# A change to a kernel

A Trainium2 kernel in raw Bass for eight cores. Each change is traced through the code before it is run; then its result is given, and at the end why.

## The inputs

From the reference program:

~~~python
kernel_name = 'mk_seq_preln_d1_jaxref_1024_02a35d'
def setup_inputs(seed: int = 0):
    np.random.seed(seed)
    _w = jnp.asarray
    def _L0_attn_setup():
        import jax, jax.numpy as jnp
        import numpy as np
        import math
        D_KEY = 64
        D_VALUE = 64
        NUM_HEADS = 16
        D_MODEL = D_VALUE * NUM_HEADS
        key = jax.random.key(seed)
        ks = jax.random.split(key, 5)
        B, N = (2, 2048)
        s = 1.0 / math.sqrt(D_MODEL)
        return {'x': jax.random.normal(ks[0], (B, N, D_MODEL), dtype=jnp.float32), 'Wq': jax.random.normal(ks[1], (D_MODEL, D_KEY * NUM_HEADS), dtype=jnp.float32) * s, 'Wk': jax.random.normal(ks[2], (D_MODEL, D_KEY * NUM_HEADS), dtype=jnp.float32) * s, 'Wv': jax.random.normal(ks[3], (D_MODEL, D_MODEL), dtype=jnp.float32) * s, 'Wp': jax.random.normal(ks[4], (D_MODEL, D_MODEL), dtype=jnp.float32) * s}
    _L0_attn_in = _L0_attn_setup()
    def _L0_ffn_setup():
        import jax, jax.numpy as jnp
        import numpy as np
        D_MODEL = 1024
        key = jax.random.key(seed)
        k_x, k_w, k_a1, k_a2 = jax.random.split(key, 4)
        x = jax.random.normal(k_x, (4, 2048, D_MODEL), dtype=jnp.float32)
        weight = jax.random.normal(k_w, (D_MODEL, D_MODEL), dtype=jnp.float32) * 0.02
        aux_weight1 = jax.random.normal(k_a1, (D_MODEL, D_MODEL), dtype=jnp.float32) * 0.02
        aux_weight2 = jax.random.normal(k_a2, (D_MODEL, D_MODEL), dtype=jnp.float32) * 0.02
        bias = jnp.zeros((D_MODEL,), dtype=jnp.float32)
        return {'x': x, 'weight': weight, 'aux_weight1': aux_weight1, 'aux_weight2': aux_weight2, 'bias': bias}
    _L0_ffn_in = _L0_ffn_setup()
    _d = {
        "L0_attn_x": _L0_attn_in["x"],
        "L0_attn_Wq": _L0_attn_in["Wq"],
        "L0_attn_Wk": _L0_attn_in["Wk"],
        "L0_attn_Wv": _L0_attn_in["Wv"],
        "L0_attn_Wp": _L0_attn_in["Wp"],
        "L0_ffn_weight": _L0_ffn_in["weight"],
        "L0_ffn_aux_weight1": _L0_ffn_in["aux_weight1"],
        "L0_ffn_aux_weight2": _L0_ffn_in["aux_weight2"],
        "L0_ffn_bias": _L0_ffn_in["bias"],
    }
    _x0 = _d["L0_attn_x"]
    _d["L0_attn_x"] = jax.random.normal(jax.random.fold_in(jax.random.key(seed), 1), (8, 2048, 1024), dtype=_x0.dtype)
    del _x0
    return _d
~~~

## The kernel

This version passes the check below. Lines that stand in the diff are not repeated here, as marked.

~~~python
import contextlib
from collections import deque
import numpy as np
import ml_dtypes
import concourse.bass as bass
import concourse.mybir as mybir
from concourse.bass_utils import run_bass_kernel_spmd
F32 = mybir.dt.float32
BF16 = mybir.dt.bfloat16
AF = mybir.ActivationFunctionType
ALU = mybir.AluOpType
AX = mybir.AxisListType
N = 2048
D = 1024
NT = N // 128
NK = D // 128
NP = 8
EPS = 1e-5
VW = 66
QC = 256
# ... lines 21 to 26 stand in the diff
NQT = QC // 128
NPV = (NQT + 1) // 2
NFILL = 8 - 2 * NSLOT - NPV
class Sem:
    def __init__(self, handle, step):
        self.h = handle
        self.step = step
        self.n = 0
    def inc(self, instr):
        instr.then_inc(self.h, self.step)
        self.n += self.step
        return (self, self.n)
def build_program():
    nc = bass.Bass("TRN2", target_bir_lowering=False)
    x_d = nc.dram_tensor("x", [N, D], F32, kind="ExternalInput").ap()
    wqkv_d = nc.dram_tensor("wqkv", [3, NP, 128, NK * 128], F32, kind="ExternalInput").ap()
    big_d = {}
    for wn in ("w1t", "w2", "w3", "wp"):
        big_d[wn] = nc.dram_tensor(wn, [128, NK * D], F32, kind="ExternalInput").ap()
    bias_d = nc.dram_tensor("bias", [1, D], F32, kind="ExternalInput").ap()
    identb_d = nc.dram_tensor("identb", [128, 128], BF16, kind="ExternalInput").ap()
    identf_d = nc.dram_tensor("identf", [128, 128], F32, kind="ExternalInput").ap()
    out_d = nc.dram_tensor("out", [N, D], F32, kind="ExternalOutput").ap()
    ctx = contextlib.ExitStack()
    E = ctx.enter_context
    with ctx:
        def sb(name, cols, dt):
            return E(nc.sbuf_tensor(name, [128, cols], dt))
        S = sb("S", NK * N, BF16)
        aoT = sb("aoT", NP * N, BF16)
        qT = [sb(f"qT{i}", N, BF16) for i in range(2)]
        kT = [sb(f"kT{i}", N, BF16) for i in range(2)]
        v = [sb(f"v{i}", NT * 2 * VW, BF16) for i in range(2)]
        P = [sb(f"P{i}", 1024, BF16) for i in range(NPB)]
        wsl = [[sb(f"w{n}{i}", NK * 128, BF16) for i in range(2)] for n in "qkv"]
        bufA = sb("bufA", NK * D, BF16)
# ... lines 63 to 71 stand in the diff
        sixteenth = sb("sixteenth", 128, F32)
        biasb = sb("biasb", D, F32)
        mhalf = sb("mhalf", 1, F32)
        st6 = [sb(f"st6_{i}", 12, F32) for i in range(4)]
        mv = sb("mv", 2 * NT, F32)
        ve = sb("ve", NT, F32)
# ... lines 78 to 83 stand in the diff
        nm2 = sb("nm2", NT, F32)
        gm = sb("gm", 2, F32)
        g2 = sb("g2", 1, F32)
        cb = [sb(f"cb{i}", 1, F32) for i in range(2)]
        rc = [sb(f"rc{i}", 2 * NQT, F32) for i in range(2)]
        S_k = S[:].rearrange("p (k n) -> p k n", k=NK)
        ao_k = aoT[:].rearrange("p (k n) -> p k n", k=NP)
        A_k = bufA[:].rearrange("p (k n) -> p k n", k=NK)
        B_k = bufB[:].rearrange("p (k n) -> p k n", k=NK)
        C_k = bufC[:].rearrange("p (k n) -> p k n", k=NK)
        wsl_k = [[w[:].rearrange("p (k n) -> p k n", k=NK) for w in ws] for ws in wsl]
        v_h = [t[:].rearrange("p (g c) -> p g c", c=VW) for t in v]
        aoT_f = aoT[:].bitcast(F32)
        bufC_f = bufC[:].bitcast(F32)
        x_tile = [aoT_f[:, D * t:D * (t + 1)] for t in range(8)]
        x_tile += [xs[:, D * t:D * (t + 1)] for t in range(6)]
        x_tile += [bufC_f[:, D * t:D * (t + 1)] for t in range(2)]
        S_f = S[:].bitcast(F32)
        xn2T = [S[:, 1024 * i:1024 * (i + 1)].rearrange("p (k n) -> p k n", k=NK) for i in range(3)]
        th = [S_f[:, 2048 + 1024 * i:2048 + 1024 * (i + 1)] for i in range(3)]
        sc = [E(nc.psum_tensor(f"sc{i}", [128, 1024], F32)) for i in range(NSLOT)]
        pv = [E(nc.psum_tensor(f"pv{i}", [128, 512], F32)) for i in range(NPV)]
        fl = [E(nc.psum_tensor(f"fl{i}", [128, 512], F32)) for i in range(NFILL)]
        bank = []
        for t in sc:
            bank += [t[:, 0:512], t[:, 512:1024]]
        PV0 = len(bank)
        bank += [t[:] for t in pv]
        FL0 = len(bank)
        bank += [t[:] for t in fl]
        bank_b = [b.bitcast(BF16) for b in bank]
        bank_free = [None] * 8
        TE, VE, SE, SP, GP = nc.tensor, nc.vector, nc.scalar, nc.sync, nc.gpsimd
        def esem(name):
            return Sem(E(nc.semaphore(name)), 1)
        def dsem(name):
# ... lines 120 to 125 stand in the diff
        d_B = [dsem(f"d_B{i}") for i in range(4)]
        d_C = [dsem(f"d_C{i}") for i in range(4)]
        d_o = [dsem(f"d_o{i}") for i in range(3)]
        waited = {}
        def need(eng, *tokens):
            for tok in tokens:
                if tok is None:
                    continue
                sem, n = tok
# ... lines 135 to 140 stand in the diff
        x_in = [(d_x[t], 16) for t in range(NT)]
        def load_slice(n, p):
            return d_w[n][p % 2].inc(GP.dma_start(wsl[n][p % 2][:], wqkv_d[n, p]))
# ... lines 144 to 154 stand in the diff
        for i in range(2):
            gp_ones = s_gp.inc(GP.memset(v[i][:], 1.0))
        def load_big(dst, sems, wn, after):
            need(GP, *after)
            got = []
            for i in range(4):
                got.append(sems[i].inc(GP.dma_start(dst[:, 2048 * i:2048 * (i + 1)],
                                                    big_d[wn][:, 2048 * i:2048 * (i + 1)])))
            return got
        ring = {"banks": list(range(8)), "i": 0}
        def next_bank():
            b = ring["banks"][ring["i"] % len(ring["banks"])]
            ring["i"] += 1
            need(TE, bank_free[b])
            return b
# ... lines 170 to 195 stand in the diff
            for j in range(4):
                t = 4 * g + j
                for k in range(NK):
# ... lines 199 to 239 stand in the diff
            for k in range(NK):
# ... lines 241 to 252 stand in the diff
            for k in range(NK):
# ... lines 254 to 265 stand in the diff
        iters = [(p, c, u) for p in range(NP) for c in range(NCQ) for u in range(NU)]
        def emit_qk(t):
# ... lines 268 to 274 stand in the diff
                for h in range(2):
                    ins = TE.matmul(sc[s][:, 512 * h + QC * i:512 * h + QC * (i + 1)],
                                    kT[p % 2][64 * h:64 * (h + 1), 128 * m:128 * (m + 1)],
                                    qT[p % 2][64 * h:64 * (h + 1), QC * c:QC * (c + 1)],
                                    start=True, stop=True, tile_position=(64 * h, 0),
                                    skip_group_check=True)
            qk_mm[t] = s_te.inc(ins)
            qk_done[p] = qk_mm[t]
        def emit_exp(t):
            p, c, u = iters[t]
            s = t % NSLOT
            need(SE, qk_mm[t], cb_in[p], pv_mm.get(t - NPB))
            exp_in[t] = s_se.inc(SE.activation(P[t % NPB][:], sc[s][:], AF.Exp,
                                               bias=cb[p % 2][:], scale=0.125))
            bank_free[2 * s] = bank_free[2 * s + 1] = exp_done[p] = exp_in[t]
        def emit_pv(t):
# ... lines 291 to 351 stand in the diff
            b = next_bank()
            need(TE, *fold["wp_in"], aoT_in[(NP - 1, (128 * t) // QC)])
# ... lines 354 to 359 stand in the diff
            wp_add[(t, fh)] = bank_free[b] = s_ve.inc(VE.tensor_add(xh, xh, bank[b]))
# ... lines 361 to 572 stand in the diff
    return nc
_NC_CACHE = {}
def _get_nc():
    if "nc" not in _NC_CACHE:
        _NC_CACHE["nc"] = build_program()
    return _NC_CACHE["nc"]
def _rows(w):
    w = np.asarray(w, dtype=np.float32)
    return np.ascontiguousarray(w.reshape(NK, 128, -1).transpose(1, 0, 2).reshape(128, -1))
def _slices(w):
    w = np.asarray(w, dtype=np.float32)
    return w.reshape(NK, 128, NP, 128).transpose(2, 1, 0, 3).reshape(NP, 128, NK * 128)
def kernel(L0_attn_x, L0_attn_Wq, L0_attn_Wk, L0_attn_Wv, L0_attn_Wp,
           L0_ffn_weight, L0_ffn_aux_weight1, L0_ffn_aux_weight2, L0_ffn_bias):
    x = np.ascontiguousarray(np.asarray(L0_attn_x, dtype=np.float32))
    shared = {
        "wqkv": np.ascontiguousarray(np.stack([_slices(L0_attn_Wq), _slices(L0_attn_Wk), _slices(L0_attn_Wv)])),
        "wp": _rows(L0_attn_Wp),
        "w1t": _rows(np.asarray(L0_ffn_weight, dtype=np.float32).T),
        "w2": _rows(L0_ffn_aux_weight1),
        "w3": _rows(L0_ffn_aux_weight2),
        "bias": np.ascontiguousarray(np.asarray(L0_ffn_bias, dtype=np.float32).reshape(1, D)),
        "identb": np.eye(128, dtype=ml_dtypes.bfloat16),
        "identf": np.eye(128, dtype=np.float32),
    }
    nc = _get_nc()
    in_maps = [{"x": np.ascontiguousarray(x[b]), **shared} for b in range(8)]
    res = run_bass_kernel_spmd(nc, in_maps, core_ids=list(range(8)))
    return np.stack([r["out"] for r in res.results], axis=0)
~~~

## The check

Each version is built for the chip and then run in the instruction-level simulator with its race detector on. The run must end, and the outputs must be finite and agree with the reference within bounds. A version can fail by a data race, a semaphore race, a deadlock, NaN or inf, wrong values, a read of memory that it has not written, or a refusal by the build. The simulator fills memory that was never written with NaN and refuses most reads of bytes that still belong to an earlier tile.

## Change 1, to the kernel above

~~~diff
--- before.py
+++ after.py
@@ -21,6 +21,7 @@
 NSLOT = 3
 BATCH = 2
 NPB = 4
+NXN = 4
 NCQ = N // QC
 MPI = 1024 // (2 * QC)
 NU = NT // MPI
@@ -63,9 +64,9 @@
         bufB = sb("bufB", NK * D, BF16)
         bufC = sb("bufC", NK * D, BF16)
         xs = sb("xs", 6 * D, F32)
-        xn = [sb(f"xn{i}", D, BF16) for i in range(3)]
+        xn = [sb(f"xn{i}", D, BF16) for i in range(NXN)]
         ao = [sb(f"ao{i}", QC, BF16) for i in range(2)]
-        sq = sb("sq", N, BF16)
+        sq = [sb(f"sq{i}", N, BF16) for i in range(2)]
         identb = sb("identb_sb", 128, BF16)
         identf = sb("identf_sb", 128, F32)
         onesb = sb("onesb", 1, BF16)
@@ -78,6 +79,7 @@
         rs = sb("rs", NT, F32)
         rs1 = sb("rs1", NT, F32)
         nm = sb("nm", NT, F32)
+        bm = sb("bm", NT, F32)
         mv2 = sb("mv2", 2 * NT, F32)
         ve2 = sb("ve2", NT, F32)
         rs2 = sb("rs2", NT, F32)
@@ -120,6 +122,7 @@
             return Sem(E(nc.semaphore(name)), 16)
         s_te, s_ve, s_se, s_gp = esem("s_te"), esem("s_ve"), esem("s_se"), esem("s_gp")
         d_c = dsem("d_c")
+        d_b = dsem("d_b")
         d_x = [dsem(f"d_x{t}") for t in range(NT)]
         d_w = [[dsem(f"d_w{n}{i}") for i in range(2)] for n in "qkv"]
         d_A = [dsem(f"d_A{i}") for i in range(4)]
@@ -135,6 +138,8 @@
                 if waited.get((eng, sem), 0) < n:
                     eng.wait_ge(sem.h, n)
                     waited[(eng, sem)] = n
+        d_c.inc(SP.dma_start(identb[:], identb_d))
+        const_in = d_c.inc(SP.dma_start(identf[:], identf_d))
         for t in range(NT):
             x_rows = x_d[128 * t:128 * (t + 1), :]
             d_x[t].inc(SP.dma_start(x_tile[t], x_rows))
@@ -144,11 +149,6 @@
         w_in = {}
         for n in (1, 0, 2):
             w_in[(n, 0)] = load_slice(n, 0)
-        GP.dma_start(identb[:], identb_d).then_inc(d_c.h, 16)
-        GP.dma_start(identf[:], identf_d).then_inc(d_c.h, 16)
-        GP.dma_start(biasb[:], bias_d.partition_broadcast(128)).then_inc(d_c.h, 16)
-        d_c.n = 48
-        const_in = (d_c, 48)
         GP.memset(mhalf[:], -0.5)
         GP.memset(sixteenth[:], -1.0 / 16.0)
         GP.memset(onesb[:], 1.0)
@@ -170,26 +170,45 @@
         S_in = [None] * 4
         k_in, q_in, v_in = {}, {}, {}
         proj_mm = {}
-        def unit_k(p, g):
-            b = next_bank()
-            need(TE, w_in[(1, p)], S_in[g])
+        sq_in = {}
+        g_mm = {}
+        def proj_mms(n, p, g, b):
+            need(TE, w_in[(n, p)], S_in[g])
             for k in range(NK):
-                ins = TE.matmul(bank[b], wsl_k[1][p % 2][:, k, :], S_k[:, k, 512 * g:512 * (g + 1)],
+                ins = TE.matmul(bank[b], wsl_k[n][p % 2][:, k, :], S_k[:, k, 512 * g:512 * (g + 1)],
                                 start=(k == 0), stop=(k == NK - 1))
-            mm = proj_mm[(1, p)] = s_te.inc(ins)
-            need(VE, mm, qk_done.get(p - 2), sq_done.get((1, p - 2)))
+                if k < NK - 1:
+                    yield 1
+            proj_mm[(n, p)] = s_te.inc(ins)
+        def square(n, src, p, g, got):
+            need(VE, got, g_mm.get((n, p - 1)))
+            cols = slice(512 * g, 512 * (g + 1))
+            sq_in[(n, p, g)] = s_ve.inc(VE.tensor_mul(sq[n][:, cols], src[p % 2][:, cols], src[p % 2][:, cols]))
+        def evict_k(p, g, b, mm):
+            need(VE, mm, qk_done.get(p - 2))
             k_in[(p, g)] = bank_free[b] = s_ve.inc(
                 VE.tensor_copy(kT[p % 2][:, 512 * g:512 * (g + 1)], bank[b]))
+            square(1, kT, p, g, k_in[(p, g)])
+        def evict_q(p, g, b, mm, eng=None):
+            if eng is SE:
+                need(SE, mm)
+                q_in[(p, g)] = bank_free[b] = s_se.inc(
+                    SE.copy(qT[p % 2][:, 512 * g:512 * (g + 1)], bank[b]))
+            else:
+                need(VE, mm, qk_done.get(p - 2))
+                q_in[(p, g)] = bank_free[b] = s_ve.inc(
+                    VE.tensor_copy(qT[p % 2][:, 512 * g:512 * (g + 1)], bank[b]))
+            square(0, qT, p, g, q_in[(p, g)])
+        def unit_k(p, g):
+            b = next_bank()
+            yield from proj_mms(1, p, g, b)
+            evict_k(p, g, b, proj_mm[(1, p)])
+            yield 1
         def unit_q(p, g):
             b = next_bank()
-            need(TE, w_in[(0, p)], S_in[g])
-            for k in range(NK):
-                ins = TE.matmul(bank[b], wsl_k[0][p % 2][:, k, :], S_k[:, k, 512 * g:512 * (g + 1)],
-                                start=(k == 0), stop=(k == NK - 1))
-            mm = proj_mm[(0, p)] = s_te.inc(ins)
-            need(VE, mm, qk_done.get(p - 2), sq_done.get((0, p - 2)))
-            q_in[(p, g)] = bank_free[b] = s_ve.inc(
-                VE.tensor_copy(qT[p % 2][:, 512 * g:512 * (g + 1)], bank[b]))
+            yield from proj_mms(0, p, g, b)
+            evict_q(p, g, b, proj_mm[(0, p)])
+            yield 1
         def unit_v(p, g):
             b = next_bank()
             need(TE, w_in[(2, p)], S_in[g])
@@ -199,41 +218,47 @@
                     ins = TE.matmul(bank[b][:, 128 * j:128 * (j + 1)], S_k[:, k, 128 * t:128 * (t + 1)],
                                     wsl_k[2][p % 2][:, k, :], start=(k == 0), stop=(k == NK - 1),
                                     skip_group_check=True)
+                    if (j, k) != (3, NK - 1):
+                        yield 0.25
             mm = proj_mm[(2, p)] = s_te.inc(ins)
             need(VE, mm, pv_done.get(p - 2), gp_ones)
             v_in[(p, g)] = bank_free[b] = s_ve.inc(VE.tensor_copy(
                 v_h[p % 2][:, 8 * g:8 * (g + 1), 0:64],
                 bank[b].rearrange("p (g c) -> p g c", c=64)))
-        sq_done = {}
-        g_mm = {}
-        def unit_g1(p):
-            b = next_bank()
-            for n, src, got in ((0, qT, q_in), (1, kT, k_in)):
-                need(VE, g_mm.get(n), *[got[(p, g)] for g in range(4)])
-                m = sq_done[(n, p)] = s_ve.inc(VE.tensor_mul(sq[:], src[p % 2][:], src[p % 2][:]))
-                need(TE, m)
+            yield 0.25
+        def run(unit):
+            for _ in unit:
+                pass
+        g_in = {}
+        cb_in = {}
+        def guard1(p, b):
+            for n in range(2):
+                need(TE, gp_ones, *[sq_in[(n, p, g)] for g in range(4)])
                 for t in range(NT):
-                    ins = TE.matmul(bank[b][:, NT * n + t:NT * n + t + 1], sq[:, 128 * t:128 * (t + 1)],
+                    ins = TE.matmul(bank[b][:, 256 + NT * n + t:256 + NT * n + t + 1],
+                                    sq[n][:, 128 * t:128 * (t + 1)],
                                     onesb[:], start=True, stop=True, skip_group_check=True)
-                g_mm[0] = g_mm[1] = s_te.inc(ins)
-            need(VE, g_mm[0], g_in.get("gm_read"))
-            g_in["gm"] = bank_free[b] = s_ve.inc(VE.tensor_reduce(
-                gm[:], bank[b][:, 0:2 * NT].rearrange("p (n t) -> p n t", n=2), AX.X, ALU.max))
-        g_in = {}
-        def unit_g2(p):
-            b = next_bank()
+                g_mm[(n, p)] = s_te.inc(ins)
+            def evict():
+                need(VE, g_mm[(1, p)], g_in.get("gm_read"))
+                g_in["gm"] = bank_free[b] = s_ve.inc(VE.tensor_reduce(
+                    gm[:], bank[b][:, 256:256 + 2 * NT].rearrange("p (n t) -> p n t", n=2), AX.X, ALU.max))
+            return evict
+        def guard2(p, b):
             need(TE, g_in["gm"], const_in)
-            mm = g_in["gm_read"] = s_te.inc(TE.transpose(bank[b][0:2, 0:128], gm[:], identf[:]))
-            need(VE, mm, g_in.get("g2_read"))
-            g_in["g2"] = bank_free[b] = s_ve.inc(VE.reduce_max(g2[0:2, :], bank[b][0:2, 0:128], axis=AX.X))
-        cb_in = {}
-        def unit_g3(p):
-            b = next_bank()
+            mm = g_in["gm_read"] = s_te.inc(TE.transpose(bank[b][0:2, 256:384], gm[:], identf[:]))
+            def evict():
+                need(VE, mm, g_in.get("g2_read"))
+                g_in["g2"] = bank_free[b] = s_ve.inc(VE.reduce_max(g2[0:2, :], bank[b][0:2, 256:384], axis=AX.X))
+            return evict
+        def guard3(p, b):
             need(TE, g_in["g2"], gp_ones)
-            mm = g_in["g2_read"] = s_te.inc(TE.matmul(bank[b][:, 0:1], sixteenth[0:2, :], g2[0:2, :],
+            mm = g_in["g2_read"] = s_te.inc(TE.matmul(bank[b][:, 256:257], sixteenth[0:2, :], g2[0:2, :],
                                                       start=True, stop=True))
-            need(VE, mm, exp_done.get(p - 2))
-            cb_in[p] = bank_free[b] = s_ve.inc(VE.tensor_copy(cb[p % 2][:], bank[b][:, 0:1]))
+            def evict():
+                need(VE, mm, exp_done.get(p - 2))
+                cb_in[p] = bank_free[b] = s_ve.inc(VE.tensor_copy(cb[p % 2][:], bank[b][:, 256:257]))
+            return evict
         fold = {"w12": [], "w123": {}}
         def unit_w12(e, ch):
             b = next_bank()
@@ -241,12 +266,15 @@
                 need(TE, A_in[k // 2], B_in[k // 2])
                 ins = TE.matmul(bank[b], B_k[:, k, 128 * e:128 * (e + 1)],
                                 A_k[:, k, 512 * ch:512 * (ch + 1)], start=(k == 0), stop=(k == NK - 1))
+                if k < NK - 1:
+                    yield 1
             fold["w12_mm"] = s_te.inc(ins)
             need(VE, fold["w12_mm"])
             fold["w12_in"] = bank_free[b] = s_ve.inc(
                 VE.tensor_copy(C_k[:, e, 512 * ch:512 * (ch + 1)], bank[b]))
-        def load_w3():
-            fold["w3_in"] = load_big(bufA, d_A, "w3", [fold["w12_mm"]])
+            if (e, ch) == (NK - 1, 1):
+                fold["w3_in"] = load_big(bufA, d_A, "w3", [fold["w12_mm"]])
+            yield 1
         def unit_w123(ct, fh):
             b = next_bank()
             need(TE, fold["w12_in"])
@@ -254,12 +282,15 @@
                 need(TE, fold["w3_in"][k // 2])
                 ins = TE.matmul(bank[b], C_k[:, k, 128 * ct:128 * (ct + 1)],
                                 A_k[:, k, 512 * fh:512 * (fh + 1)], start=(k == 0), stop=(k == NK - 1))
+                if k < NK - 1:
+                    yield 1
             fold["w123_mm"] = s_te.inc(ins)
             need(VE, fold["w123_mm"], fold["w12_mm"])
             fold["w123_in"] = bank_free[b] = s_ve.inc(
                 VE.tensor_copy(B_k[:, ct, 512 * fh:512 * (fh + 1)], bank[b]))
-        def load_wp():
-            fold["wp_in"] = load_big(bufC, d_C, "wp", [fold["w123_mm"]])
+            if (ct, fh) == (NK - 1, 1):
+                fold["wp_in"] = load_big(bufC, d_C, "wp", [fold["w123_mm"]])
+            yield 1
         qk_mm, exp_in, pv_mm = {}, {}, {}
         qk_done, exp_done, pv_done = {}, {}, {}
         norm_in, ao_mm, aoT_in = {}, {}, {}
@@ -268,7 +299,7 @@
             p, c, u = iters[t]
             s = t % NSLOT
             need(TE, bank_free[2 * s], bank_free[2 * s + 1])
-            need(TE, *[q_in[(p, g)] for g in range((QC * c) // 512, (QC * c + QC - 1) // 512 + 1)])
+            need(TE, q_in[(p, (QC * c) // 512)])
             for i in range(MPI):
                 m = MPI * u + i
                 need(TE, k_in[(p, m // 4)])
@@ -291,61 +322,63 @@
             p, c, u = iters[t]
             need(TE, exp_in[t])
             if u == 0:
-                need(TE, *[bank_free[PV0 + j] for j in range(NPV)])
+                need(TE, bank_free[PV0])
             for i in range(MPI):
                 m = MPI * u + i
                 need(TE, v_in[(p, m // 4)])
                 for qt in range(NQT):
                     for h in range(2):
-                        col = VW * ((qt % 2) * 2 + h)
+                        col = VW * (qt * 2 + h)
                         off = 512 * h + QC * i + 128 * qt
-                        ins = TE.matmul(bank[PV0 + qt // 2][:, col:col + 65],
+                        ins = TE.matmul(bank[PV0][:, col:col + 65],
                                         P[t % NPB][:, off:off + 128],
                                         v[p % 2][:, VW * (2 * m + h):VW * (2 * m + h) + 65],
-                                        start=(u == 0 and i == 0 and qt % 2 == 0 and h == 0),
+                                        start=(u == 0 and i == 0 and qt == 0 and h == 0),
                                         stop=(u == NU - 1 and i == MPI - 1), skip_group_check=True)
             pv_mm[t] = s_te.inc(ins)
             pv_done[p] = pv_mm[t]
         def emit_norm(p, c):
             i = (p * NCQ + c) % 2
+            nb = 2 * NQT
             need(VE, pv_done[p], norm_in.get((p * NCQ + c) - 2))
-            nb = min(NQT, 2) * 2
-            for j in range(NPV):
-                sums = bank[PV0 + j][:, 0:VW * nb].rearrange("p (g c) -> p g c", c=VW)
-                m = s_ve.inc(VE.reciprocal(rc[i][:, nb * j:nb * (j + 1)], sums[:, :, 64]))
+            sums = bank[PV0][:, 0:VW * nb].rearrange("p (g c) -> p g c", c=VW)
+            m = s_ve.inc(VE.reciprocal(rc[i][:], sums[:, :, 64]))
             need(VE, m, ao_mm.get((p * NCQ + c) - 2))
-            for j in range(NPV):
-                sums = bank[PV0 + j][:, 0:VW * nb].rearrange("p (g c) -> p g c", c=VW)
-                r = rc[i][:, nb * j:nb * (j + 1)].unsqueeze(2).to_broadcast([128, nb, 64])
-                m = s_ve.inc(VE.tensor_tensor(
-                    ao[i][:, 64 * nb * j:64 * nb * (j + 1)].rearrange("p (g c) -> p g c", c=64),
-                    sums[:, :, 0:64], r, ALU.mult))
-                bank_free[PV0 + j] = m
-            norm_in[p * NCQ + c] = m
-        def unit_ao(p, c):
+            norm_in[p * NCQ + c] = bank_free[PV0] = s_ve.inc(VE.tensor_tensor(
+                ao[i][:].rearrange("p (g c) -> p g c", c=64), sums[:, :, 0:64],
+                rc[i][:].unsqueeze(2).to_broadcast([128, nb, 64]), ALU.mult))
+        def turn_ao(p, c, b):
             i = (p * NCQ + c) % 2
-            b = next_bank()
             need(TE, norm_in[p * NCQ + c], const_in)
             for qt in range(NQT):
                 ins = TE.transpose(bank_b[b][:, 128 * qt:128 * (qt + 1)],
                                    ao[i][:, 128 * qt:128 * (qt + 1)], identb[:])
             ao_mm[p * NCQ + c] = s_te.inc(ins)
-            need(VE, ao_mm[p * NCQ + c])
-            aoT_in[(p, c)] = bank_free[b] = s_ve.inc(
-                VE.tensor_copy(ao_k[:, p, QC * c:QC * (c + 1)], bank_b[b][:, 0:QC]))
+            def evict():
+                need(VE, ao_mm[p * NCQ + c])
+                aoT_in[(p, c)] = bank_free[b] = s_ve.inc(
+                    VE.tensor_copy(ao_k[:, p, QC * c:QC * (c + 1)], bank_b[b][:, 0:QC]))
+            return evict
         xr = {}
         x1_in, add_done, x2_in, xn2_in, t2_mm, xn2T_in, ff_mm, tanh_in, th_in, out_in = ({} for _ in range(10))
         xn_read = {}
         wp_add = {}
+        stage = {"tail": False}
+        late = []
+        def scalar_soon(thunk):
+            if stage["tail"]:
+                thunk()
+            else:
+                late.append(thunk)
         def reload(t):
             need(SP, add_done.get(t - 6), xn_in[8 + t % 6])
             xr[t] = d_x[t].inc(SP.dma_start(xs[:, D * (t % 6):D * (t % 6 + 1)], x_d[128 * t:128 * (t + 1), :]))
         def x1_tile(t):
             return xs[:, D * (t % 6):D * (t % 6 + 1)]
         def emit_base(t):
-            need(GP, xr[t], rs1_in[t])
-            x1_in[t] = s_gp.inc(GP.tensor_scalar(x1_tile(t), x1_tile(t), rs1[:, t:t + 1], nm[:, t:t + 1],
-                                                 ALU.mult, ALU.add))
+            need(GP, xr[t], rs1_in)
+            x1_in[t] = s_gp.inc(GP.tensor_scalar(x1_tile(t), x1_tile(t), rs1[:, t:t + 1], bm[:, t:t + 1],
+                                                 ALU.mult, ALU.subtract))
         def unit_wp(t, fh):
             if fh == 0:
                 emit_base(t)
@@ -354,6 +387,8 @@
             for k in range(NK):
                 ins = TE.matmul(bank[b], ao_k[:, k, 128 * t:128 * (t + 1)],
                                 C_k[:, k, 512 * fh:512 * (fh + 1)], start=(k == 0), stop=(k == NK - 1))
+                if k < NK - 1:
+                    yield 1
             mm = s_te.inc(ins)
             need(VE, mm, x1_in[t])
             xh = x1_tile(t)[:, 512 * fh:512 * (fh + 1)]
@@ -361,212 +396,255 @@
             need(VE, wp_add[(t, fh)])
             st = st6[t % 4]
             m = s_ve.inc(VE.bn_stats(st[:, 6 * fh:6 * (fh + 1)], xh))
-            if fh == 0:
-                return
-            need(VE, m)
-            m = s_ve.inc(VE.bn_aggr(mv2[:, 2 * t:2 * t + 2], st[:]))
-            need(VE, m)
-            m = s_ve.inc(VE.tensor_scalar(ve2[:, t:t + 1], mv2[:, 2 * t + 1:2 * t + 2], EPS, None, ALU.add))
-            need(GP, m, gp_ones)
-            m = s_gp.inc(GP.tensor_tensor(rs2[:, t:t + 1], ve2[:, t:t + 1], mhalf[:], ALU.pow))
-            need(VE, m)
-            m = s_ve.inc(VE.tensor_scalar(nm2[:, t:t + 1], mv2[:, 2 * t:2 * t + 1], rs2[:, t:t + 1], -1.0,
-                                          ALU.mult, ALU.mult))
-            need(SE, m, xn_read.get(t - 3))
-            xn2_in[t] = s_se.inc(SE.activation(xn[t % 3][:], x1_tile(t), AF.Identity,
-                                               bias=nm2[:, t:t + 1], scale=rs2[:, t:t + 1]))
+            if fh == 1:
+                need(VE, m)
+                m = s_ve.inc(VE.bn_aggr(mv2[:, 2 * t:2 * t + 2], st[:]))
+                need(VE, m)
+                m = s_ve.inc(VE.tensor_scalar(ve2[:, t:t + 1], mv2[:, 2 * t + 1:2 * t + 2], EPS, None, ALU.add))
+                need(GP, m, gp_ones)
+                m = s_gp.inc(GP.tensor_tensor(rs2[:, t:t + 1], ve2[:, t:t + 1], mhalf[:], ALU.pow))
+                need(GP, m)
+                if stage["tail"]:
+                    m = s_gp.inc(GP.tensor_scalar(nm2[:, t:t + 1], mv2[:, 2 * t:2 * t + 1], rs2[:, t:t + 1],
+                                                  -1.0, ALU.mult, ALU.mult))
+                    need(SE, m, xn_read.get(t - NXN), wp_add[(t, 1)])
+                    xn2_in[t] = s_se.inc(SE.activation(xn[t % NXN][:], x1_tile(t), AF.Identity,
+                                                       bias=nm2[:, t:t + 1], scale=rs2[:, t:t + 1]))
+                else:
+                    need(GP, xn_read.get(t - NXN), wp_add[(t, 1)])
+                    xn2_in[t] = s_gp.inc(GP.tensor_scalar(xn[t % NXN][:], x1_tile(t), mv2[:, 2 * t:2 * t + 1],
+                                                          rs2[:, t:t + 1], ALU.subtract, ALU.mult))
+            yield 1
         def unit_t2(t):
             b = next_bank()
             need(TE, xn2_in[t])
             for k in range(NK):
-                ins = TE.transpose(bank_b[b][:, 128 * k:128 * (k + 1)], xn[t % 3][:, 128 * k:128 * (k + 1)],
+                ins = TE.transpose(bank_b[b][:, 128 * k:128 * (k + 1)], xn[t % NXN][:, 128 * k:128 * (k + 1)],
                                    identb[:])
+                if k < NK - 1:
+                    yield 0.25
             xn_read[t] = s_te.inc(ins)
-            need(VE, xn_read[t], ff_mm.get(t - 3), proj_mm[(0, NP - 1)], proj_mm[(1, NP - 1)],
+            eng, sem = (SE, s_se) if stage["tail"] else (VE, s_ve)
+            need(eng, xn_read[t], ff_mm.get(t - 3), proj_mm[(0, NP - 1)], proj_mm[(1, NP - 1)],
                  proj_mm[(2, NP - 1)])
-            xn2T_in[t] = bank_free[b] = s_ve.inc(
-                VE.tensor_copy(S[:, 1024 * (t % 3):1024 * (t % 3 + 1)], bank_b[b][:, 0:1024]))
+            dst, src = S[:, 1024 * (t % 3):1024 * (t % 3 + 1)], bank_b[b][:, 0:1024]
+            xn2T_in[t] = bank_free[b] = sem.inc(SE.copy(dst, src) if stage["tail"] else VE.tensor_copy(dst, src))
+            yield 0.25
         def unit_ff(t, fh):
             b = next_bank()
             need(TE, fold["w123_in"], xn2T_in[t])
             for k in range(NK):
                 ins = TE.matmul(bank[b], xn2T[t % 3][:, k, :], B_k[:, k, 512 * fh:512 * (fh + 1)],
                                 start=(k == 0), stop=(k == NK - 1))
+                if k < NK - 1:
+                    yield 1
             ff_mm[t] = s_te.inc(ins)
-            need(VE, ff_mm[t], out_in.get(t - 3), const_in)
+            need(VE, ff_mm[t], out_in.get(t - 3), bias_in)
             h = th[t % 3][:, 512 * fh:512 * (fh + 1)]
-            m = bank_free[b] = s_ve.inc(VE.tensor_add(h, bank[b], biasb[:, 512 * fh:512 * (fh + 1)]))
-            need(SE, m)
-            m = s_se.inc(SE.activation(h, h, AF.Tanh))
-            need(GP, m, wp_add[(t, fh)])
-            add_done[t] = s_gp.inc(GP.tensor_add(h, h, x1_tile(t)[:, 512 * fh:512 * (fh + 1)]))
-            if fh == 1:
-                need(SP, add_done[t])
-                out_in[t] = d_o[t % 3].inc(SP.dma_start(out_d[128 * t:128 * (t + 1), :], th[t % 3]))
-                if t + 6 < NT:
-                    reload(t + 6)
-        rs1_in = {}
+            m0 = bank_free[b] = s_ve.inc(VE.tensor_add(h, bank[b], biasb[:, 512 * fh:512 * (fh + 1)]))
+            def rest():
+                need(SE, m0)
+                m = s_se.inc(SE.activation(h, h, AF.Tanh))
+                need(GP, m, wp_add[(t, fh)])
+                add_done[t] = s_gp.inc(GP.tensor_add(h, h, x1_tile(t)[:, 512 * fh:512 * (fh + 1)]))
+                if fh == 1:
+                    need(SP, add_done[t])
+                    out_in[t] = d_o[t % 3].inc(SP.dma_start(out_d[128 * t:128 * (t + 1), :], th[t % 3]))
+                    if t + 6 < NT:
+                        reload(t + 6)
+            scalar_soon(rest)
+            yield 1
         t1_mm = {}
         xn_in = {}
-        def ln1_stats(t):
+        def ln1_norm(t):
             need(VE, x_in[t])
             st = st6[t % 4]
             for h in range(2):
                 m = s_ve.inc(VE.bn_stats(st[:, 6 * h:6 * (h + 1)], x_tile[t][:, 512 * h:512 * (h + 1)]))
-            return m
-        def ln1_rest(t, m):
             need(VE, m)
-            m = s_ve.inc(VE.bn_aggr(mv[:, 2 * t:2 * t + 2], st6[t % 4][:]))
+            m = s_ve.inc(VE.bn_aggr(mv[:, 2 * t:2 * t + 2], st[:]))
             need(VE, m)
             m = s_ve.inc(VE.tensor_scalar(ve[:, t:t + 1], mv[:, 2 * t + 1:2 * t + 2], EPS, None, ALU.add))
             need(GP, m, gp_ones)
             m = s_gp.inc(GP.tensor_tensor(rs[:, t:t + 1], ve[:, t:t + 1], mhalf[:], ALU.pow))
-            need(VE, m)
-            m = s_ve.inc(VE.tensor_scalar(nm[:, t:t + 1], mv[:, 2 * t:2 * t + 1], rs[:, t:t + 1], -1.0,
-                                          ALU.mult, ALU.mult))
-            rs1_in[t] = s_ve.inc(VE.tensor_scalar(rs1[:, t:t + 1], rs[:, t:t + 1], 1.0, None, ALU.add))
-            need(SE, m, t1_mm.get(t - 3))
-            xn_in[t] = s_se.inc(SE.activation(xn[t % 3][:], x_tile[t], AF.Identity,
-                                              bias=nm[:, t:t + 1], scale=rs[:, t:t + 1]))
+            need(GP, m)
+            if t % 2 == 0:
+                m = s_gp.inc(GP.tensor_scalar(nm[:, t:t + 1], mv[:, 2 * t:2 * t + 1], rs[:, t:t + 1], -1.0,
+                                              ALU.mult, ALU.mult))
+                need(SE, m, t1_mm.get(t - NXN))
+                xn_in[t] = s_se.inc(SE.activation(xn[t % NXN][:], x_tile[t], AF.Identity,
+                                                  bias=nm[:, t:t + 1], scale=rs[:, t:t + 1]))
+            else:
+                need(GP, t1_mm.get(t - NXN))
+                xn_in[t] = s_gp.inc(GP.tensor_scalar(xn[t % NXN][:], x_tile[t], mv[:, 2 * t:2 * t + 1],
+                                                     rs[:, t:t + 1], ALU.subtract, ALU.mult))
         def ln1_turn(t):
             b = next_bank()
             need(TE, xn_in[t], const_in)
             for k in range(NK):
-                ins = TE.transpose(bank_b[b][:, 128 * k:128 * (k + 1)], xn[t % 3][:, 128 * k:128 * (k + 1)],
+                ins = TE.transpose(bank_b[b][:, 128 * k:128 * (k + 1)], xn[t % NXN][:, 128 * k:128 * (k + 1)],
                                    identb[:])
             t1_mm[t] = s_te.inc(ins)
             need(SE, t1_mm[t])
             S_in[t // 4] = bank_free[b] = s_se.inc(SE.copy(
                 S_k[:, :, 128 * t:128 * (t + 1)], bank_b[b][:, 0:1024].rearrange("p (k n) -> p k n", k=NK)))
-        A_in = B_in = None
-        st_tok = ln1_stats(0)
+        def first_proj(g):
+            b = next_bank()
+            run(proj_mms(1, 0, g, b))
+            kk = (b, proj_mm[(1, 0)])
+            b = next_bank()
+            run(proj_mms(0, 0, g, b))
+            qq = (b, proj_mm[(0, 0)])
+            def evict():
+                evict_k(0, g, *kk)
+                evict_q(0, g, *qq, eng=SE)
+            return evict
+        evicts = {}
         for t in range(NT):
-            nxt = ln1_stats(t + 1) if t + 1 < NT else None
-            ln1_rest(t, st_tok)
-            st_tok = nxt
-            if t == 7:
-                need(GP, x_in[7])
+            ln1_norm(t)
+            if t == 9:
+                need(GP, x_in[9])
                 for n in (1, 0, 2):
                     w_in[(n, 1)] = load_slice(n, 1)
             if t >= 1:
                 ln1_turn(t - 1)
-                if (t - 1) % 4 == 3:
-                    g = (t - 1) // 4
-                    unit_k(0, g)
-                    unit_q(0, g)
-                    unit_v(0, g)
+            if t >= 5 and t % 4 == 1:
+                evicts[t + 2] = first_proj(t // 4 - 1)
+            if t in evicts:
+                evicts[t]()
         ln1_turn(NT - 1)
-        unit_k(0, 3)
-        unit_q(0, 3)
-        unit_g1(0)
-        unit_g2(0)
-        unit_g3(0)
-        unit_v(0, 3)
+        run(unit_v(0, 0))
+        first_proj(3)()
         need(GP, x_in[NT - 1])
         A_in = load_big(bufA, d_A, "w1t", [])
         B_in = load_big(bufB, d_B, "w2", [])
-        def load_pair(p):
-            for n in (1, 0, 2):
-                need(GP, proj_mm[(n, p - 2)])
-                w_in[(n, p)] = load_slice(n, p)
-        load_pair(2)
-        ring["banks"] = list(range(FL0, 8))
+        bias_in = d_b.inc(GP.dma_start(biasb[:], bias_d.partition_broadcast(128)))
+        ring["banks"] = [4, 5, 6, 7]
         ring["i"] = 0
-        work = deque()
-        def queue_pair(p):
-            todo = []
-            if p + 1 < NP:
-                for g in range(4):
-                    todo.append((8, lambda g=g: unit_k(p + 1, g)))
-                for g in range(4):
-                    todo.append((8, lambda g=g: unit_q(p + 1, g)))
-                todo.append((2, lambda: unit_g1(p + 1)))
-                todo.append((8, lambda: unit_v(p + 1, 0)))
-                todo.append((1, lambda: unit_g2(p + 1)))
-                todo.append((8, lambda: unit_v(p + 1, 1)))
-                todo.append((1, lambda: unit_g3(p + 1)))
-                todo.append((8, lambda: unit_v(p + 1, 2)))
-                todo.append((8, lambda: unit_v(p + 1, 3)))
-                if p + 3 < NP:
-                    todo.append((0, lambda: load_pair(p + 3)))
-            folds = []
-            for j in range(32):
-                if j < 16:
-                    folds.append((8, lambda j=j: unit_w12(j // 2, j % 2)))
-                else:
-                    folds.append((8, lambda j=j: unit_w123((j - 16) // 2, j % 2)))
-                if j == 15:
-                    folds.append((0, load_w3))
-                if j == 31:
-                    folds.append((0, load_wp))
-            lo = 34 * p // 7
-            hi = 34 * (p + 1) // 7
-            todo += folds[lo:hi]
-            return todo
-        tail_queue = deque()
-        tail_next = [0]
-        def push_tail(t):
-            tail_queue.append((8, lambda: unit_wp(t, 0)))
-            tail_queue.append((8, lambda: unit_wp(t, 1)))
-            if t >= 2:
-                tail_queue.append((8, lambda: unit_ff(t - 2, 0)))
-                tail_queue.append((8, lambda: unit_ff(t - 2, 1)))
-            if t >= 1:
-                tail_queue.append((2, lambda: unit_t2(t - 1)))
+        run(unit_v(0, 1))
+        guard1(0, next_bank())()
         for t in range(BATCH):
             emit_qk(t)
+        guard2(0, next_bank())()
+        need(VE, xn_in[NT - 2], xn_in[NT - 1])
+        VE.tensor_tensor(bm[:], mv[:].rearrange("p (t c) -> p t c", c=2)[:, :, 0], rs[:], ALU.mult)
+        rs1_in = s_ve.inc(VE.tensor_scalar(rs1[:], rs[:], 1.0, None, ALU.add))
+        guard3(0, next_bank())()
+        ring["banks"] = [FL0]
+        units = deque()
+        cur = []
+        def advance(cost):
+            if not cur and units:
+                cur.append(units.popleft())
+            while cur and cost > 0:
+                c = next(cur[0], None)
+                if c is None:
+                    cur.pop()
+                else:
+                    cost -= c
+        def finish():
+            if cur:
+                run(cur.pop())
+        folds = deque()
+        for j in range(16):
+            folds.append(lambda j=j: unit_w12(j // 2, j % 2))
+        for j in range(16):
+            folds.append(lambda j=j: unit_w123(j // 2, j % 2))
+        N_FOLD = [4, 4, 4, 4, 5, 6, 5]
+        def queue_pair(p):
+            units.append(unit_v(p, 2))
+            units.append(unit_v(p, 3))
+            if p + 1 == NP:
+                return
+            for g in range(4):
+                units.append(unit_k(p + 1, g))
+            for g in range(4):
+                units.append(unit_q(p + 1, g))
+            last = [lambda: unit_v(p + 1, 0), lambda: unit_v(p + 1, 1)]
+            mine = [folds.popleft() for _ in range(N_FOLD[p])]
+            for make in (mine + last if p == NP - 2 else last + mine):
+                units.append(make())
+        def push_tail(t):
+            units.append(unit_wp(t, 0))
+            if t >= 2:
+                units.append(unit_ff(t - 2, 0))
+            units.append(unit_wp(t, 1))
+            if t >= 1:
+                units.append(unit_t2(t - 1))
+            if t >= 2:
+                units.append(unit_ff(t - 2, 1))
+        def push_chunk(c):
+            for t in range((QC * c) // 128, (QC * (c + 1)) // 128):
+                push_tail(t)
+        guards = {5: guard1, 6: guard2, 7: guard3}
         n_iter = len(iters)
         PERP = NCQ * NU
-        spent, total = 0.0, 0.0
         for t0 in range(0, n_iter, BATCH):
-            p = iters[t0][0]
+            p, c, u = iters[t0]
+            step = u // BATCH
             if t0 % PERP == 0:
-                while work:
-                    work.popleft()[1]()
-                work.extend(queue_pair(p))
-                total = float(sum(w[0] for w in work))
-                spent = 0.0
-                if p == NP - 1:
+                queue_pair(p)
+                extra = len(units) - 2 * NCQ if p + 1 < NP else 0
+                if p == NP - 2:
+                    need(SP, pv_mm[t0 - 1])
                     for t in range(6):
                         reload(t)
+            if (c, step) == (1, 0) and p + 2 < NP:
+                for n in (1, 0, 2):
+                    need(GP, proj_mm[(n, p)])
+                    w_in[(n, p + 2)] = load_slice(n, p + 2)
             for t in range(t0, t0 + BATCH):
                 emit_exp(t)
+            while late:
+                late.pop(0)()
             for t in range(t0 + BATCH, min(t0 + 2 * BATCH, n_iter)):
                 emit_qk(t)
-            done = t0 % PERP + BATCH
-            if p < NP - 1:
-                while work and spent < total * done / PERP:
-                    cost, thunk = work.popleft()
-                    thunk()
-                    spent += cost
+            if step == 0:
+                advance(5)
+            elif step == 2:
+                finish()
+                b, done = None, []
+                prev = (p, c - 1) if c else (p - 1, NCQ - 1)
+                if prev[0] >= 0:
+                    b = next_bank()
+                    done.append(turn_ao(*prev, b))
+                if p + 1 < NP and c in guards:
+                    done.append(guards[c](p + 1, b))
+                if done:
+                    need(VE, (s_te, s_te.n))
+                for evict in done:
+                    evict()
+                if p == NP - 1 and c:
+                    push_chunk(c - 1)
             else:
-                while tail_queue and spent < 1.6 * done:
-                    cost, thunk = tail_queue.popleft()
-                    thunk()
-                    spent += cost
+                finish()
             for t in range(t0, t0 + BATCH):
                 emit_pv(t)
-                pp, c, u = iters[t]
-                if u == NU - 1:
-                    emit_norm(pp, c)
-                    item = (1, lambda pp=pp, c=c: unit_ao(pp, c))
-                    if pp < NP - 1:
-                        work.appendleft(item)
-                        total += 1
-                    else:
-                        tail_queue.appendleft(item)
-                        while 128 * (tail_next[0] + 1) <= QC * (c + 1):
-                            push_tail(tail_next[0])
-                            tail_next[0] += 1
-        ring["banks"] = list(range(FL0, 8)) + list(range(0, FL0))
-        ring["i"] = 0
-        tail_queue.append((8, lambda: unit_ff(NT - 2, 0)))
-        tail_queue.append((8, lambda: unit_ff(NT - 2, 1)))
-        tail_queue.append((2, lambda: unit_t2(NT - 1)))
-        tail_queue.append((8, lambda: unit_ff(NT - 1, 0)))
-        tail_queue.append((8, lambda: unit_ff(NT - 1, 1)))
-        while tail_queue:
-            tail_queue.popleft()[1]()
+            if step == NU // BATCH - 1:
+                emit_norm(p, c)
+            if step == 2:
+                advance(4)
+            elif step == 1 and extra > 0 and c in (1, 3):
+                extra -= 1
+                advance(8)
+                finish()
+        while late:
+            late.pop(0)()
+        finish()
+        stage["tail"] = True
+        ring["banks"] = list(range(8))
+        ring["i"] = FL0
+        for _ in range(2):
+            run(units.popleft())
+        turn_ao(NP - 1, NCQ - 1, next_bank())()
+        push_chunk(NCQ - 1)
+        units.append(unit_ff(NT - 2, 0))
+        units.append(unit_t2(NT - 1))
+        units.append(unit_ff(NT - 2, 1))
+        units.append(unit_ff(NT - 1, 0))
+        units.append(unit_ff(NT - 1, 1))
+        while units:
+            run(units.popleft())
         for s in d_o:
             SP.wait_ge(s.h, s.n)
         nc.all_engine_barrier()
~~~

### Trace

1. Hunks in order.
- `NXN = 4`. `xn` gets four buffers, `sq` two, `bm` is new.
- New semaphore `d_b`. The identity loads move to SP on `d_c`.
- Projection units become generators, and squares follow each eviction.
- Guards move to column 256 of a bank passed in.
- Fold units yield and start the `w3` and `wp` loads.
- `emit_qk`, `emit_pv` and `emit_norm` drop loops. `turn_ao` takes a bank.
- `emit_base` uses `bm`. The layer norms move partly to GP. `rest` is deferred through `late`.
- New prologue, main loop and tail order.

2. Constants: NQT=2, NPV=1, NFILL=1, MPI=2, NU=8, NCQ=8, PV0=6, FL0=7. Steps run 0 to 3. With NPV=1 the pv and norm indices equal the old ones, and `(256c)//512` is the single old `q_in` index.

3. SBUF bytes per partition: S and aoT 65536, qT and kT 16384, v 8448, P 8192, wsl 12288, A/B/C 49152, xs 24576, xn 8192, ao 1024, sq 8192, identities 768, sixteenth 512, biasb 4096, small tensors 1018. The sum is 208378. The Trainium skill, "SBUF — State Buffer", gives about 208 KiB usable, which is 212992, so about 4600 bytes remain for padding.

4. Semaphores. `const_in` is (d_c, 32), the full count of both DMAs. `bias_in` has its own semaphore and is assigned before any `unit_ff` runs. Every `need` names a token already emitted, so the waits form no cycle.

5. Prologue banks. Is a projection bank reused before its delayed eviction sets `bank_free`? Turns 0 to 4 take banks 0 to 4. `first_proj(0)` at t=5 takes 5 and 6, turns 5 and 6 take 7 and 0, and the eviction comes at t=7. At t=9 the projection takes 3 and 4, turns take 5 and 6, eviction at t=11. At t=13 it takes 1 and 2, turns take 3 and 4, eviction at t=15. Turn 15 takes 5, `unit_v(0,0)` 6, `first_proj(3)` 7 and 0. No bank comes round early. VE and SE evict different banks.

6. Ring [4,5,6,7]: `unit_v(0,1)` takes 4, guard1 5, guard2 6, guard3 7. `emit_qk(2)` waits on `bank_free[4]` and `[5]`, and `emit_pv` at u=0 on `bank_free[6]`.

7. `ln1_norm`. GP reads `rs` after `need(GP, m)`. It reads `mv` and `x_tile` behind the VE token that follows `bn_aggr` and `x_in`. All GP operands are SBUF. `t1_mm.get(t - 4)` was emitted at trip t-3 and guards the `xn` slot.

8. `bm` = mean·rs, so `emit_base` gives x·(rs+1) − mean·rs, the old value. `xn_in[15]` is a GP token after the wait on `rs[15]`, so `rs` is written. The `bm` instruction has no increment of its own. `rs1_in` sits on the next VE instruction, and the Trainium skill, "PSUM — Partial Sum Buffer", states that the VectorE queue is strict FIFO. The first read comes at p=7, after GP waited on `w123_mm`, itself behind much later VE tokens.

9. Removed `sq_done` waits. Can `evict_k(p)` overwrite `kT` under the square of p-2? `guard1(p-2)` waits on `sq_in` on TE, and its eviction makes VE wait on `g_mm[(1, p-2)]` before any later eviction. `g_mm.get((n, p - 1))` guards the rewrite of `sq[n]`.

10. Unit count. `advance` opens at most one unit. Each chunk runs one at steps 0 to 1 and one at steps 2 to 3, so 16 per pair. A pair queues 12 + N_FOLD: 16 for p=0 to 3, then 17, 18, 17, with `extra` 1, 2, 1 spent at c=1 and c=3. N_FOLD sums to 32.

11. Readiness. `unit_v(p,2)` finishes at step 1 and is read at step 2 (m=8 to 11). `unit_v(p,3)` finishes at step 3 before `emit_pv` (m=12 to 15). K units end by c=2 and Q units by c=4, so guard1 at c=5 finds all `sq_in`. `cb_in[p+1]` is set at c=7. For p=6 the two V units come last and finish by c=7, step 3. The slice load at (c=1, step 0) waits on `proj_mm[(2,p)]`, by then the token of `unit_v(p,3)`.

12. Bank 7 at step 2. `finish()` at step 1 has already closed the open group. `turn_ao` writes bytes 0 to 511, and the guards write from byte 1024. Could VE read while TE still writes the bank? `need(VE, (s_te, s_te.n))` precedes both evictions. The guard's `start=True` clears bits and not data, as the same PSUM page says, and nothing accumulates there. `bank_free[7]` ends as the later VE token. At (0,0) `b` is None and c is not in `guards`. An open group in bank 7 interleaves only with matmuls on banks 0 to 6.

13. Norm. `ao_mm[idx-2]` was emitted at step 2 of chunk idx-1, so the wait is real.

14. Folds. `w12` fills p=0 to 3, and the `w3` load waits on the last `w12_mm`. `w123` fills p=4 to 6, and the `wp` load waits on the last `w123_mm`. The early reload at p=6 waits on `xn_in[8..13]` and takes `d_x` from 16 to 32.

15. Pair 7. After the two V units the loop runs 13 units: wp(0,0), wp(0,1), wp(1,0), wp(1,1), t2(0), wp(2,0), ff(0,0), wp(2,1), t2(1), ff(0,1), wp(3,0), ff(1,0), wp(3,1). Each deferred `rest` drains one step later, long before `out_in[0]` or `xr[6]` is needed. `t2(0)` waits on `proj_mm[(2,7)]` before it overwrites S. GP writes `xn[0..3]` behind `wp_add`, which follows a TE token later than `t1_mm[15]`.

16. Tail. t2(2) takes bank 7, ff(1,1) bank 0 behind its exp token, `turn_ao(7,7)` bank 1. In general wp(t,1) follows t2(t-4), t2(t) follows ff(t-3,1), ff(t,0) follows `out_in[t-3]`, and wp(t,0) follows `reload(t)` from ff(t-6,1). The reload waits on `add_done`, which lies downstream of the SE read of `x1_tile` through t2 and ff. The end order ff(14,0), t2(15), ff(14,1), ff(15,·) keeps slots 2 and 0 apart.

17. No certain or possible fault was found in the printed lines. The riskiest new access is the shared bank 7 at step 2, closed by `need(VE, (s_te, s_te.n))`. Next comes `bm`, closed by `need(GP, xr[t], rs1_in)`. The group check on interleaved matmuls is not printed, and the Trainium skill does not say. The version is forecast to pass.

Verdict before the run: it passes the check (chance of passing: 77 in 100).

### Result

The version passed the check. It also gave the right result on a Trainium2 chip.

## Why change 1 passed

A near version failed with a data race:

~~~text
PsumBankConflict: PSUM bank conflict (core 0): DVE READ(fl0) and the earlier PE WRITE(fl0) both use PSUM bank 7, partitions 0-31, and nothing orders them: the earlier instruction is PE instruction #1033 and engine DVE is only synchronized with PE instructions through #1004.
Prior Instruction I-1655 :  PE Matmult out=[dt.float32@fl0_set+284:[[512, 128], [1, 1]]] in=[dt.bfloat16@onesb_set:[[1, 128], [1, 1]], dt.bfloat16@sq1_set+1536:[[2048, 128], [1, 128]]] start_tensor_calc=True stop_tensor_calc=True tile_size=(128, 128) tile_position=(0, 0) 
[cut]
~~~

From that version to this one:

~~~diff
--- before.py
+++ after.py
@@ -611,4 +611,6 @@
                 if p + 1 < NP and c in guards:
                     done.append(guards[c](p + 1, b))
+                if done:
+                    need(VE, (s_te, s_te.n))
                 for evict in done:
                     evict()
~~~

The riskiest place is bank 7 (`fl0`) at `step == 2`, where one bank `b` serves both `turn_ao` and a guard. The rule comes from the Trainium skill, "PSUM — Partial Sum Buffer": two engines on the same bank and quadrant at once collide, even on disjoint columns.

`turn_ao` writes bytes 0 to 511, and its eviction waits only on `ao_mm`. `guard1` then issues 32 matmuls into columns 256 to 287 of the same bank. `need(VE, (s_te, s_te.n))` makes VE wait for the latest TE token, which sits on the guard's last matmul, so both evictions start after every TE write to the bank.

The near version lacks that line. Its message names I-1655, writing `fl0_set+284` from `sq1_set+1536`. That is `guard1` at n=1, t=12: 256+16+12 = 284 and 128·12 = 1536. It is the 29th guard matmul, and 1004+29 = 1033, so #1004 is likely the last transpose, which carries `ao_mm`. The DVE read is likely `VE.tensor_copy(ao_k[:, p, ...], bank_b[b][:, 0:QC])`.

The same overlap with `guard2` and `guard3` is closed by the same line (not run without it). The kernel before the change gave each of these units its own `next_bank()` call, which waited on `bank_free`.

The trace in hindsight. Step 12 decided it: it asked whether VE could read bank 7 while TE still wrote it, and closed on `need(VE, (s_te, s_te.n))`, the line the near version lacks. The sum of 208378 bytes in step 3 and the bank and unit orders of steps 5, 10, 15 and 16 recount correctly. Step 3 assumed that padding fits in the remaining bytes, and step 17 left the group check open. The version passed the check, which settles both. Step 8 rested the `bm` write on VectorE queue order, and the detector raised no race there.

To carry over. When a change places two results in disjoint columns of one PSUM bank and quadrant, and TensorE does not wait for the first eviction before it writes the second result, check that each eviction waits for the last TensorE write to that bank, not only for the write of its own columns.
